# A change to a kernel

A Trainium2 kernel in raw Bass. Each change is traced through the code before it is run; then its result is given, and at the end why.

## The inputs

From the reference program:

~~~python
kernel_name = 'mk_gnn_resnorm_d4_gnn_r8_aa80c3'
~~~

The reference program's inputs, by name, type and shape:

~~~text
x: float32 [256, 768]
src: int32 [4352]
dst: int32 [4352]
edge_type_3: int32 [4352]
edge_type_34: int32 [4352]
L0_gnn_query_embs: float32 [8, 64, 768]
L0_gnn_W_rel1: float32 [3, 768, 768]
L0_gnn_W_root1: float32 [768, 768]
L0_gnn_b1: float32 [768]
L0_gnn_W_rel2: float32 [3, 768, 768]
L0_gnn_W_root2: float32 [768, 768]
L0_gnn_b2: float32 [768]
L0_gnn_Wg: float32 [768, 1536]
L0_gnn_bg: float32 [768]
L0_gnn_Wq: float32 [768, 1536]
L0_gnn_bq: float32 [768]
L1_gnn_W: float32 [768, 768]
L1_gnn_b: float32 [768]
L2_gnn_W1: float32 [3, 768, 768]
L2_gnn_q1: float32 [768, 4]
L2_gnn_k1: float32 [768, 4]
L2_gnn_b1: float32 [768]
L2_gnn_W2: float32 [3, 768, 768]
L2_gnn_q2: float32 [768, 1]
L2_gnn_k2: float32 [768, 1]
L2_gnn_b2: float32 [768]
L3_gnn_W_rel: float32 [34, 768, 768]
L3_gnn_W_root: float32 [768, 768]
L3_gnn_b_rgcn: float32 [768]
L3_gnn_W_gcn: float32 [768, 768]
L3_gnn_b_gcn: float32 [768]
~~~

## The kernel

This version passes the check below. Parts that the changes do not touch are left out, as marked.

~~~python
from contextlib import ExitStack
import concourse.bass as bass
from concourse import mybir
P = 128
F32 = mybir.dt.float32
F32R = mybir.dt.float32r
BF16 = mybir.dt.bfloat16
I32 = mybir.dt.int32
ALU = mybir.AluOpType
ACT = mybir.ActivationFunctionType
AX = mybir.AxisListType
NODES, FEAT, EDGES = 256, 768, 4352
NT = NODES // P
KC = FEAT // P
EC = EDGES // P
HALF = FEAT // 2
# ... lines 17 to 23 stand in the diff
CAP = 2 * P
THIRD = FEAT // 3
PAIRS34 = R34 // 2
CREDIT = 7
def build(nc, A):
    with ExitStack() as ctx:
        def sb(name, shape, dt=F32):
            return ctx.enter_context(nc.sbuf_tensor(name, shape, dt))
        def sem(name):
            return ctx.enter_context(nc.semaphore(name))
        PS = ctx.enter_context(nc.psum_tensor("PS", [P, 8, 512], F32))
        W = [sb(f"W{i}", [P, KC, FEAT]) for i in range(2)]
        xN, hN = sb("xN", [P, NT, FEAT]), sb("hN", [P, NT, FEAT])
        xT, hT = sb("xT", [P, KC, NODES]), sb("hT", [P, KC, NODES])
        SMALL = 16 * 11
        AI = sb("AI", [P, NT, NODES])
        base = (nc.sbuf_base + 63) // 64 * 64
        ctx.enter_context(nc.sbuf_tensor("stretch", [P, 111 * 256], F32))
        def put(name, shape, dt, at):
            return nc.alloc_sbuf_tensor_at(name, shape, dt, offset=base + int(at * 1024))
        MT = [put(f"MT{i}", [P, KC, NODES], F32, 6 * i) for i in range(2)]
        CNT = put("CNT", [P, R3, NT, NODES], F32, 12)
        NRM = put("NRM", [P, R3, NT, NODES], F32, 18)
        S1 = put("S1", [P, EC, NODES], BF16, 24)
        arena = put("arena", [P, 14848], F32, 41)
        selmem = put("selmem", [P, 3072], F32, 99)
        ident, ones = sb("ident", [P, P]), sb("ones", [P, P])
# ... lines 51 to 56 left out
        biasN = sb("biasN", [P, 6, FEAT])
# ... lines 58 to 60 left out
        RC = sb("RC", [P, 2, NODES])
        stats, mv = sb("stats", [P, NT, 2, 6]), sb("mv", [P, NT, 2])
        sd, rstd = sb("sd", [P, NT]), sb("rstd", [P, NT])
        eps = sb("eps", [P, 1])
        dinv = sb("dinv", [P, NT])
        rmax, nmax = sb("rmax", [P, 8]), sb("nmax", [P, 8])
        zsum, zinv = sb("zsum", [P, 8]), sb("zinv", [P, 8])
# ... lines 68 to 96 stand in the diff
        MS = [[put(f"M{x}{b}", [P, KC, NODES], F32R, 77 + 12 * b + 6 * i) for b in range(2)] for i, x in enumerate(("hi", "lo"))]
        XS = [put(f"X{x}", [P, NT, FEAT], F32R, 6 * i) for i, x in enumerate(("hi", "lo"))]
        BB = put("BB", [P, NT * NODES], F32R, 12)
        CT = [put(f"CT{j}", [P, NODES], F32R, 14 + j) for j in range(2)]
        YS = [[put(f"Y{x}{b}", [P, THIRD], F32R, 16 + 2 * b + i) for b in range(2)] for i, x in enumerate(("hi", "lo"))]
        OS = [put(f"OS{j}", [P, 2, NODES], BF16, 20 + j) for j in range(2)]
        OT = [put(f"OT{j}", [P, 2, P], BF16, 22 + 0.5 * j) for j in range(2)]
# ... lines 104 to 115 left out
        key_ready, rc_step = sem("key_ready"), sem("rc_step")
# ... lines 117 to 121 left out
        keys_in, x_in, q_in, small_in, out_done = (sem(n) for n in ("keys_in", "x_in", "q_in", "small_in", "out_done"))
        w_in = [sem("w_in0"), sem("w_in1")]
        qd_in = [sem("qd_in0"), sem("qd_in1")]
        w_used = sem("w_used")
        pool_step, consts = sem("pool_step"), sem("consts")
        dve_step, act_step = sem("dve_step"), sem("act_step")
        sel_ready, s1_ready, e_ready = sem("sel_ready"), sem("s1_ready"), sem("e_ready")
        cnt_summed, cnt_copied = sem("cnt_summed"), sem("cnt_copied")
# ... lines 130 to 138 stand in the diff
        h_turned, hN_ready = sem("h_turned"), sem("hN_ready")
        var_ready, sd_ready, ln_done, x_turned, xT_ready = (sem(n) for n in ("var_ready", "sd_ready", "ln_done", "x_turned", "xT_ready"))
        gcn_scaled, gcn_sum = sem("gcn_scaled"), sem("gcn_sum")
        cn_turned, cn_ready = sem("cn_turned"), sem("cn_ready")
        xr_copied, xr_turned, xrT_copied = sem("xr_copied"), sem("xr_turned"), sem("xrT_copied")
        qk_done, qk_copied, qkn_done, qkn_copied = sem("qk_done"), sem("qk_copied"), sem("qkn_done"), sem("qkn_copied")
        key_spread, score_done, max_ready, exp_done = sem("key_spread"), sem("score_done"), sem("max_ready"), sem("exp_done")
        p_ready, p_turned, pt_copied, att_sum, att_done = (sem(n) for n in ("p_ready", "p_turned", "pt_copied", "att_sum", "att_done"))
        elu_min, elu_exp = sem("elu_min"), sem("elu_exp")
        enc_done, h1_copied = sem("enc_done"), sem("h1_copied")
        run_ready, offs_done, d1_ready, c34_done, slots_ready, bad_ready, bad_summed, flag_ready, idx_ready = (
            sem(n) for n in ("run_ready", "offs_done", "d1_ready", "c34_done", "slots_ready", "bad_ready", "bad_summed",
                             "flag_ready", "idx_ready"))
        zero_out, tab_out, slot_in, sorted_out, sorted_in = (sem(n) for n in ("zero_out", "tab_out", "slot_in", "sorted_out", "sorted_in"))
        xs_hi, xs_ready, oh_ready, b_done, bb_ready, c_done, rc_max, rc_ready = (
            sem(n) for n in ("xs_hi", "xs_ready", "oh_ready", "b_done", "bb_ready", "c_done", "rc_max", "rc_ready"))
        msum_done, ms_hi, ms_ready, w_hi, w_lo, y_done, y_hi, y_ready, scat_done, ct_ready = (
            sem(n) for n in ("msum_done", "ms_hi", "ms_ready", "w_hi", "w_lo", "y_done", "y_hi", "y_ready", "scat_done", "ct_ready"))
# ... lines 157 to 166 left out
        def _(sp):
            for i, n in enumerate(("src", "dst", "t3", "t34")):
                sp.dma_start(keys[:, i, :], A[n].rearrange("(p c) -> p c", c=EC)).then_inc(keys_in, 16)
            for i in range(2):
                sp.dma_start(qT[i][:], turned(A["qT"])[:, :, i * NODES:(i + 1) * NODES]).then_inc(q_in, 16)
            for m, w in enumerate(stream):
                if m >= 2:
                    sp.wait_ge(w_used, m - 1)
                sp.dma_start(W[m % 2][:], turned(w)).then_inc(w_in[m % 2], 16)
            with sp.Fori(0, LOOP34 + 1) as i:
                for j in range(2):
                    sp.wait_ge(w_used, i * 2 + (FIRST34 + j - 1))
# ... lines 179 to 184 left out
            sp.dma_start(A["out"].rearrange("(t p) f -> p t f", p=P), xN[:]).then_inc(out_done, 16)
            sp.wait_ge(out_done, 16)
        @block.gpsimd
        def _(pool):
            steps = [0]
            def then(ins):
                steps[0] += 1
                ins.then_inc(pool_step, 1)
                pool.wait_ge(pool_step, steps[0])
            pool.dma_start(xN[:], A["x"].rearrange("(t p) f -> p t f", p=P)).then_inc(x_in, 16)
            pool.dma_start(xT[:], turned(A["xT"])).then_inc(x_in, 16)
            for i, n in enumerate(("b1", "b2", "bq")):
                pool.dma_start(biasT[:, i, :], A[n].rearrange("(p t) -> p t", t=KC)).then_inc(small_in, 16)
            for i, n in enumerate(("bg", "L1_b", "L2_b1", "L2_b2", "b_rgcn", "b_gcn")):
                pool.dma_start(biasN[:, i, :], A[n].partition_broadcast(P)).then_inc(small_in, 16)
            for t, n in ((qk1, "qk1"), (qk2, "qk2")):
                pool.dma_start(t[:], turned(A[n])).then_inc(small_in, 16)
# ... lines 202 to 216 left out
            for j in range(2):
                v = RED[64 * j:64 * j + 64]
                then(nc.gpsimd.affine_select(out=v, in_=v, compare_op=ALU.not_equal, fill=1.0, base=j,
                                             pattern=[[2, PAIRS], [-1, BN]], channel_multiplier=0))
            then(nc.gpsimd.memset(ident[:], 0.0))
            nc.gpsimd.affine_select(out=ident[:], in_=ident[:], compare_op=ALU.not_equal, fill=1.0, base=0,
                                    pattern=[[-1, P]], channel_multiplier=1).then_inc(consts, 1)
# ... lines 224 to 240 stand in the diff
            for c in range(EC):
                pool.indirect_dma_start(PAY[:, c, 1:2], None, slot_tab, bass.IndirectOffsetOnAxis(GIX[:, c:c + 1], 0)
                                        ).then_inc(slot_in, 16)
            pool.wait_ge(slot_in, 16 * EC)
            for c in range(EC):
                pool.indirect_dma_start(by_rel, bass.IndirectOffsetOnAxis(POS[:, c:c + 1], 0), PAY[:, c, :], None
                                        ).then_inc(sorted_out, 16)
            pool.wait_ge(sorted_out, 16 * EC)
            pool.dma_start(KS[:].rearrange("p a b -> p (a b)"), by_rel[0:R34 * CAP].rearrange("(p a) b -> p (a b)", p=P)).then_inc(sorted_in, 16)
            pool.dma_start(SLB[:], slot_tabb.partition_broadcast(P)).then_inc(sorted_in, 16)
        @block.tensor
        def _(pe):
            def weights(m):
                pe.wait_ge(w_in[m % 2], 16 * (m // 2 + 1))
            def natural(bank, T, Wm, first=True, last=True):
                for t in range(NT):
                    for h in range(2):
                        for k in range(KC):
                            mm = pe.matmul(PS[:, bank + 2 * t + h, 0:HALF], T[:, k, t * P:(t + 1) * P],
                                           Wm[:, k, h * HALF:(h + 1) * HALF],
                                           start=first and k == 0, stop=last and k == KC - 1)
                return mm
# ... lines 263 to 269 left out
            def counts(n, e):
                pe.wait_ge(e_ready, n + 1)
                pe.wait_ge(cnt_copied, n)
                for s in range(NT):
                    for c in range(EC):
                        mm = pe.matmul(PS[:, 4, s * NODES:(s + 1) * NODES], S1[:, c, s * P:(s + 1) * P], E[e][:, c, :],
                                       start=c == 0, stop=c == EC - 1)
                mm.then_inc(cnt_summed, 1)
            def spread_counts(n, cnt):
                pe.wait_ge(cnt_copied, n + 1)
                pe.wait_ge(nrm_ready, n)
# ... lines 281 to 293 stand in the diff
                for j in range(3):
                    if not isinstance(n, int) or n * 3 + j > 1:
                        pe.wait_ge(mt_copied, n * 3 + j - 1)
                    for kk in range(2):
# ... lines 298 to 308 left out
            def to_turned(bank, N):
                for k in range(KC):
                    for t in range(NT):
                        mm = pe.transpose(PS[:, bank + k // 2, (k % 2) * NODES + t * P:(k % 2) * NODES + (t + 1) * P],
                                          N[:, t, k::KC], ident[:])
                return mm
# ... lines 315 to 346 stand in the diff
                if g == 0:
                    pe.wait_ge(x_in, 32)
                else:
                    pe.wait_ge(gate_done, 1)
# ... lines 351 to 353 left out
                turned_product(0, srcT, W[m0 % 2], last=False).then_inc(w_used, 1)
                for r in range(R3):
                    if g == 0:
                        pe.wait_ge(nrm_ready, r + 1)
                    n = g * R3 + r
                    aggregate(n, src, NRM[:, r])
                    pe.wait_ge(mt_copied, 3 * (n + 1))
                    weights(m0 + 1 + r)
                    mm = turned_product(0, MT[n % 2], W[(m0 + 1 + r) % 2], first=False, last=r == R3 - 1)
# ... lines 363 to 369 stand in the diff
                        for c in range(EC):
                            mm = pe.matmul(PS[0:R34, 5, NODES:2 * NODES], OHB[:, :, c], E[1][:, c, :], start=c == 0, stop=c == EC - 1)
                        mm.then_inc(c34_done, 1)
                    if n == 1:
                        pe.wait_ge(bad_ready, 1)
                        pe.matmul(PS[:, 4, 0:1], ones[0:R34, :], bad[0:R34, 0:1], start=True, stop=True).then_inc(bad_summed, 1)
# ... lines 376 to 412 stand in the diff
                pe.wait_ge(qiT_copied, g + 1)
                weights(m0 + 6)
                turned_product(3, qiT, W[(m0 + 6) % 2], first=False).then_inc(w_used, 1)
                pe.wait_ge(gate_done, g + 1)
                to_natural(0, hT).then_inc(h_turned, 1)
# ... lines 418 to 424 left out
            natural(4, xT, W[m % 2]).then_inc(w_used, 1)
# ... lines 426 to 441 left out
            for l, (H, qk, T) in enumerate(((HEADS1, qk1, xT), (1, qk2, hT))):
                m0 = 16 + R3 * l
                for r in range(R3):
# ... lines 445 to 451 left out
                    natural(4 * (r % 2), T, W[m % 2]).then_inc(w_used, 1)
# ... lines 453 to 474 left out
                for h in range(H):
# ... lines 476 to 480 left out
                    for t in range(NT):
# ... lines 482 to 492 left out
                        for part in range(FEAT // H // width):
                            at = h * (FEAT // H) + part * width
# ... lines 495 to 552 left out
            def scatter(p, s, last=False):
# ... lines 554 to 557 left out
                for t in range(NT):
                    at = 3 * t + q
# ... lines 560 to 588 left out
            with pe.Else():
# ... lines 590 to 592 left out
                def relation(r, j, nxt=True, last=False):
                    if nxt:
                        counts(r + (R3 + 1), j % 2)
                    pe.wait_ge(nrm_ready, r + (R3 + 1))
# ... lines 597 to 603 left out
                    mm.then_inc(w_used, 1)
# ... lines 605 to 610 left out
                pe.wait_ge(w_used, FIRST34 + R34)
                pe.sem_inc(enc_done, 1)
# ... lines 613 to 617 left out
            natural(4, hT, W[m % 2]).then_inc(w_used, 1)
            gcn_aggregate(2)
        @block.scalar
# ... lines 621 to 639 stand in the diff
                    if r >= 2:
                        act.wait_ge(w_used, 1 + 7 * g + 1 + (r - 1))
                    mt_copy(n, n % 2)
                act.wait_ge(w_used, 7 * g + 5)
                for m in range(KC):
                    ins = nc.scalar.activation(hT[:, m, :], PS[:, m // 2, (m % 2) * NODES:(m % 2 + 1) * NODES], ACT.Relu,
# ... lines 646 to 661 stand in the diff
                act.wait_ge(w_used, 7 * g + 8)
                for m in range(KC):
                    ins = nc.scalar.activation(alphaT[:, m, :], PS[:, 3 + m // 2, (m % 2) * NODES:(m % 2 + 1) * NODES],
                                               ACT.Sigmoid, bias=biasT[:, 2, m:m + 1])
                ins.then_inc(alpha_done, 1)
            def norm_x(n):
                act.wait_ge(var_ready, n)
                nc.scalar.activation(sd[:], mv[:, :, 1], ACT.Sqrt, bias=eps[:, 0:1]).then_inc(sd_ready, 1)
            def turn_x(n):
                act.wait_ge(x_turned, n)
                nc.scalar.copy(xT[:], turned_out(0)).then_inc(xT_ready, 1)
            def scale_rows(n):
                act.wait_ge(w_used, 16 if n == 1 else FIRST34 + R34 + 1)
                if n == 1:
                    act.wait_ge(dinv_ready, 1)
                for t in range(NT):
                    ins = nc.scalar.activation(hN[:, t, :].rearrange("p (h f) -> p h f", h=2), PS[:, 4 + 2 * t:6 + 2 * t, 0:HALF],
                                               ACT.Copy, scale=dinv[:, t:t + 1])
                ins.then_inc(gcn_scaled, 1)
# ... lines 681 to 686 left out
            for l, H in enumerate((HEADS1, 1)):
                for r in range(R3):
                    act.wait_ge(w_used, 17 + l * R3 + r)
                    for t in range(NT):
                        ins = nc.scalar.copy(XR[:, r, t, :].rearrange("p (h f) -> p h f", h=2),
                                             PS[:, 4 * (r % 2) + 2 * t:4 * (r % 2) + 2 * t + 2, 0:HALF])
                    ins.then_inc(xr_copied, 1)
                act.wait_ge(qkn_copied, l + 1)
                for h in range(H):
                    act.wait_ge(key_spread, u0 // 2 + h + 1)
                    for t in range(NT):
# ... lines 698 to 700 left out
                        for r in range(R3):
                            ins = nc.scalar.activation(SC[u % 2][:, r * NODES:(r + 1) * NODES],
                                                       PS[:, 4 + r // 2, (r % 2) * NODES:(r % 2 + 1) * NODES], ACT.Identity,
                                                       bias=qkN[:, t, r, h:h + 1])
# ... lines 705 to 759 left out
            with act.If(overflow < 1):
                for part in range(1):
                    nc.scalar.copy(XS[0][:], xN[:]).then_inc(xs_hi, 1)
# ... lines 763 to 771 left out
            with act.Else():
                counts_copy(R3, A34[0])
                def relation(r, j, nxt=True):
                    if nxt:
                        act.wait_ge(nrm_ready, r + R3)
                        counts_copy(r + (R3 + 1), A34[1 - j])
                    act.wait_ge(w_used, r + (FIRST34 - 1))
# ... lines 779 to 785 left out
            nc.scalar.copy(hT[:], turned_out(4)).then_inc(hN_ready, 1)
# ... lines 787 to 789 left out
        def _(dve):
            steps = [0]
            def then(ins):
                steps[0] += 1
                ins.then_inc(dve_step, 1)
# ... lines 795 to 801 stand in the diff
            then(V.memset(eps[:], 1e-5))
            dve.wait_ge(keys_in, 64)
            then(V.tensor_copy(keyf[:], keys[:]))
# ... lines 805 to 822 stand in the diff
                                                op0=ALU.is_equal, op1=ALU.mult))
                    if r == 2:
                        dve.wait_ge(cnt_summed, 1)
                    onehot(E[r % 2], ekey[:, r % 2, :]).then_inc(e_ready, 1)
# ... lines 827 to 833 stand in the diff
            then(V.tensor_tensor(AI[:], CNT[:, 0], CNT[:, 1], ALU.add))
            then(V.tensor_tensor(AI[:], AI[:], CNT[:, 2], ALU.add))
            for s in range(NT):
                ins = V.tensor_tensor(AI[:, s, s * P:(s + 1) * P], AI[:, s, s * P:(s + 1) * P], ident[:], ALU.add)
# ... lines 838 to 843 stand in the diff
            then(V.tensor_tensor(OH, relid[:].unsqueeze(2).to_broadcast([P, R34, EC]), rel.unsqueeze(1).to_broadcast([P, R34, EC]),
                                 ALU.is_equal))
            V.tensor_copy(OHB, OH)
            then(V.memset(KEEP, 1.0))
            then(V.memset(KEEP.rearrange("p (r c) -> p r c", r=R34)[:, :, 0:1], 0.0))
            V.tensor_tensor_scan(RUN, KEEP, OH.rearrange("p r c -> p (r c)"), 0.0, ALU.mult, ALU.add).then_inc(run_ready, 1)
# ... lines 850 to 862 left out
            then(V.scalar_tensor_tensor(out=t34f[:, 2, :], in0=t34f[:, 0, :], scalar=float(CAP), in1=t34f[:, 2, :],
                                        op0=ALU.is_ge, op1=ALU.mult))
            then(V.tensor_tensor(POS[:], t34f[:, 1, :], t34f[:, 2, :], ALU.add))
            then(V.scalar_tensor_tensor(out=t34f[:, 2, :], in0=rel, scalar=float(NODES), in1=keyf[:, 1, :], op0=ALU.mult, op1=ALU.add))
# ... lines 867 to 872 stand in the diff
            then(V.tensor_tensor_scan(INCL, ones[0:R34, 0:1].to_broadcast([R34, NODES]), PRES, 0.0, ALU.mult, ALU.add))
            then(V.tensor_tensor(SLOT1, INCL, PRES, ALU.mult))
            V.tensor_copy(SLOTB, SLOT1).then_inc(slots_ready, 1)
            then(V.tensor_scalar(bad[0:R34, 0:1], INCL[:, NODES - 1:NODES], float(P), None, ALU.is_gt))
            V.scalar_tensor_tensor(out=bad[0:R34, 0:1], in0=bad[0:R34, 1:2], scalar=float(CAP), in1=bad[0:R34, 0:1],
                                   op0=ALU.is_gt, op1=ALU.add).then_inc(bad_ready, 1)
# ... lines 879 to 902 stand in the diff
                then(V.tensor_tensor(tanhT, tanhT, hT[:], ALU.subtract))
                dve.wait_ge(alpha_done, g + 1)
                then(V.tensor_tensor(tanhT, tanhT, alphaT, ALU.mult))
                V.tensor_tensor(hT[:], hT[:], tanhT, ALU.add).then_inc(gate_done, 1)
                dve.wait_ge(h_turned, g + 1)
                for t in range(NT):
                    ps = PS[:, 2 * t:2 * t + 2, :].rearrange("p b n -> p (b n)")[:, 0:FEAT].rearrange("p (k n) -> p k n", k=KC)
                    if g == 0:
                        ins = V.tensor_copy(hN[:, t, :].rearrange("p (n k) -> p k n", k=KC), ps)
                    else:
                        xv = xN[:, t, :].rearrange("p (n k) -> p k n", k=KC)
                        ins = V.tensor_tensor(xv, ps, xv, ALU.add)
                if g == 0:
                    ins.then_inc(hN_ready, 1)
                else:
                    then(ins)
            def layer_norm(n):
                for t in range(NT):
                    for h in range(2):
                        ins = V.bn_stats(stats[:, t, h, :], xN[:, t, h * HALF:(h + 1) * HALF])
                then(ins)
                for t in range(NT):
                    ins = V.bn_aggr(mv[:, t, :], stats[:, t, :, :])
                ins.then_inc(var_ready, 1)
                dve.wait_ge(sd_ready, n)
                then(V.reciprocal(rstd[:], sd[:]))
                for t in range(NT):
                    ins = V.tensor_scalar(xN[:, t, :], xN[:, t, :], mv[:, t, 0:1], rstd[:, t:t + 1], ALU.subtract, ALU.mult)
                ins.then_inc(ln_done, 1)
                dve.wait_ge(ln_done, n)
            def gcn_out(n, bias):
                then(V.tensor_tensor(xN[:], xN[:], biasN[:, bias, :].unsqueeze(1).to_broadcast([P, NT, FEAT]), ALU.add))
                dve.wait_ge(gcn_sum, n)
                for t in range(NT):
                    xv = xN[:, t, :].rearrange("p (h f) -> p h f", h=2)
                    ins = V.scalar_tensor_tensor(out=xv, in0=PS[:, 2 * t:2 * t + 2, 0:HALF], scalar=dinv[:, t:t + 1], in1=xv,
# ... lines 939 to 946 left out
            for t in range(NT):
                ins = V.tensor_copy(CN[:, t, :], PS[:, 4 + 2 * t:6 + 2 * t, :].rearrange("p b n -> p (b n)")[:, 0:FEAT])
# ... lines 949 to 952 left out
            for l, (H, bias) in enumerate(((HEADS1, 2), (1, 3))):
# ... lines 954 to 985 left out
                for h in range(H):
                    for t in range(NT):
                        c = (u0 + 2 * h + t) % 8
                        for part in range(FEAT // H // width):
                            at = h * (FEAT // H) + part * width
                            other = biasN[:, bias, at:at + width] if l == 0 else xN[:, t, at:at + width]
                            dest = hN if l == 0 else xN
                            ins = V.scalar_tensor_tensor(out=dest[:, t, at:at + width],
# ... lines 994 to 1013 left out
            def pair_onehots(p):
                dve.wait_ge(c_done, p + CREDIT)
                for j in range(2):
                    V.tensor_tensor(OS[j][:], iota1[:].unsqueeze(1).to_broadcast([P, 2, NODES]),
                                    KS[:, bass.ds(p * 4 + 2 * j, 2), 0:1].to_broadcast([P, 2, NODES]), ALU.is_equal)
                    ins = V.tensor_tensor(OT[j][:], iota1[:, 0:P].unsqueeze(1).to_broadcast([P, 2, P]),
# ... lines 1020 to 1059 left out
            def onehot34(r, rel, buf):
# ... lines 1061 to 1063 left out
                onehot(E[buf], ekey[:, buf, :]).then_inc(e_ready, 1)
            def normalise34(r, j):
                dve.wait_ge(deg_spread, r + (R3 + 1))
                V.tensor_scalar(RC[:, 0, :], PS[:, 5, 0:NODES], 1.0, None, ALU.max).then_inc(rc_step, 1)
                dve.wait_ge(rc_step, r * 2 + 1)
                V.reciprocal(RC[:, 1, :], RC[:, 0, :]).then_inc(rc_step, 1)
                dve.wait_ge(rc_step, r * 2 + 2)
                dve.wait_ge(agg_done, (r + (2 * R3 - 1)) * 3)
                V.tensor_tensor(N34[j], A34[j], RC[:, 1, :].unsqueeze(1).to_broadcast([P, NT, NODES]), ALU.mult).then_inc(nrm_ready, 1)
            dve.wait_ge(sorted_in, 32)
            overflow = dve.value_load(flag[0:1, 0:1])
            with dve.If(overflow < 1):
                for x in (rc_ready, ms_ready, y_ready):
                    dve.sem_inc(x, CREDIT)
                pair_onehots(0)
                dve.wait_ge(xs_hi, 1)
                V.tensor_tensor(XS[1][:], xN[:], XS[0][:].bitcast(F32), ALU.subtract).then_inc(xs_ready, 1)
# ... lines 1081 to 1089 left out
            with dve.Else():
                onehot(S1[:], keyf[:, 0, :]).then_inc(s1_ready, 1)
# ... lines 1092 to 1098 left out
                normalise34(R34 - 1, 1)
            dve.wait_ge(enc_done, 1)
            V.tensor_tensor(hN[:], PS[:, 0:3, :].rearrange("p b n -> p (b n)").rearrange("p (t f) -> p t f", t=NT),
                            biasN[:, 4, :].unsqueeze(1).to_broadcast([P, NT, FEAT]), ALU.add).then_inc(h1_copied, 1)
# ... lines 1103 to 1109 stand in the diff
    "WgT": ("L0_gnn_Wg", "T"), "bg": ("L0_gnn_bg", None), "WqT": ("L0_gnn_Wq", "T"), "bq": ("L0_gnn_bq", None),
    "L1_W": ("L1_gnn_W", None), "L1_b": ("L1_gnn_b", None),
    "W1": ("L2_gnn_W1", None), "qk1": (("L2_gnn_q1", "L2_gnn_k1"), "cols"), "L2_b1": ("L2_gnn_b1", None),
# ... lines 1113 to 1116 left out
def kernel(**inputs):
# ... lines 1118 to 1122 left out
    for name, (source, layout) in _IN.items():
        if layout == "cols":
            a = np.concatenate([np.asarray(inputs[n]) for n in source], axis=1)
        else:
# ... lines 1127 to 1132 stand in the diff
        arrays[f"in_{name}"] = a
        handles[name] = nc.dram_tensor(f"in_{name}", a.shape, mybir.dt.from_np(a.dtype), kind="ExternalInput").ap()
    handles["out"] = nc.dram_tensor("out", (NODES, FEAT), F32, kind="ExternalOutput").ap()
    build(nc, handles)
    r = run_bass_kernel_spmd(nc, [arrays], core_ids=[0])
    return r.results[0]["out"]
~~~

## The check

Each version is built for the chip and then run in the instruction-level simulator with its race detector on. The run must end, and the outputs must be finite and agree with the reference within bounds. A version can fail by a data race, a semaphore race, a deadlock, NaN or inf, wrong values, a read of memory that it has not written, or a refusal by the build. The simulator fills memory that was never written with NaN and refuses most reads of bytes that still belong to an earlier tile.

## Change 1, to the kernel above

~~~diff
--- before.py
+++ after.py
@@ -17,7 +17,9 @@
 BATCH, QLEN = 8, 64
 BN = NODES // BATCH
 PAIRS = BN // 2
-BLOCKS = PAIRS // 2
+GATE_B = BATCH // NT
+BLOCKS = 2 * NT * 3 * PAIRS
+UNITS = NT * 3
 R3, R34 = 3, 34
 HEADS1 = 4
 SLOPE, MASKED = 0.2, -1e30
@@ -68,29 +70,28 @@
         def view(t, at, n, dt=F32):
             v = t[:, at:at + n]
             return v if dt == F32 else v.bitcast(dt)
-        QH = view(arena, 0, 6144).rearrange("p (b f) -> p b f", b=BATCH)
-        SIG = [view(arena, 6144 + 1536 * i, 1536) for i in range(2)]
-        PRD = [view(arena, 9216 + 1536 * i, 1536) for i in range(2)]
-        QD = [view(arena, 12288 + FEAT * i, FEAT) for i in range(2)]
-        qiT = SIG[0].rearrange("p (k n) -> p k n", k=KC)
-        tanhT = SIG[1].rearrange("p (k n) -> p k n", k=KC)
-        alphaT = PRD[0].rearrange("p (k n) -> p k n", k=KC)
+        QH = [put(f"QH{x}", [P, UNITS, GATE_B, THIRD], F32R, 24 + 24 * i) for i, x in enumerate(("hi", "lo"))]
+        SIG = [view(arena, 7936 + 1024 * i, 1024) for i in range(2)]
+        PRD = [view(arena, 9984 + 1024 * i, 1024) for i in range(2)]
+        QD = [view(arena, 12032 + 1024 * i, 1024) for i in range(2)]
+        qiT, tanhT = MT[0][:], MT[1][:]
+        alphaT = view(arena, 7936, 1536).rearrange("p (k n) -> p k n", k=KC)
         qiN = hN
         qT = [MT[0], MT[1]]
-        E = [view(arena, 6144 + 4352 * i, 4352, BF16).rearrange("p (c n) -> p c n", c=EC) for i in range(2)]
+        E = [put(f"E{i}", [P, EC, NODES], BF16, 72 + 17 * i)[:] for i in range(2)]
         XR = view(arena, 0, 4608).rearrange("p (r t f) -> p r t f", r=R3, t=NT)
         XT = view(arena, 4608, 4608).rearrange("p (r k n) -> p r k n", r=R3, k=KC)
         SC = [view(arena, 9216 + 768 * i, 768) for i in range(2)]
         EX = [view(arena, 10752 + 768 * i, 768) for i in range(2)]
         PT = [view(arena, 12288 + 768 * i, 768).rearrange("p (c n) -> p c n", c=R3 * NT) for i in range(2)]
-        SEL = view(selmem, 0, 2048).rearrange("p (i m) -> p i m", i=PAIRS)
-        RED = view(selmem, 2048, 512).rearrange("p (i m) -> p i m", i=PAIRS)
+        SEL = put("SEL", [P, PAIRS, P], F32R, 96)
+        RED = view(selmem, 7 * 256, 512).rearrange("p (i m) -> p i m", i=PAIRS)
         CN = view(selmem, 0, 1536).rearrange("p (t c) -> p t c", t=NT)
         NM = view(selmem, 1536, 1536).rearrange("p (t c) -> p t c", t=NT)
-        OH = view(arena, 6144, 1156).rearrange("p (r c) -> p r c", r=R34)
-        RUN = view(arena, 7300, 1156)
-        KEEP = view(arena, 8456, 1156)
-        OHB = view(arena, 9612, 578, BF16).rearrange("p (r c) -> p r c", r=R34)
+        OH = view(arena, 7936, 1156).rearrange("p (r c) -> p r c", r=R34)
+        RUN = view(arena, 9092, 1156)
+        KEEP = view(arena, 10248, 1156)
+        OHB = view(arena, 11404, 578, BF16).rearrange("p (r c) -> p r c", r=R34)
         PRES, INCL, SLOT1 = (hN[0:R34, 0, 256 * i:256 * i + 256] for i in range(3))
         SLOTB = hN[0:R34, 1, 0:128].bitcast(BF16)
         WS = [[put(f"W{x}{q}", [P, KC, THIRD], F32R, 41 + 12 * q + 6 * i) for q in range(3)] for i, x in enumerate(("hi", "lo"))]
@@ -130,9 +131,9 @@
         deg_spread, nrm_ready = sem("deg_spread"), sem("nrm_ready")
         ai_ready, deg_summed, dinv_sd, dinv_ready = sem("ai_ready"), sem("deg_summed"), sem("dinv_sd"), sem("dinv_ready")
         agg_done, mt_copied = sem("agg_done"), sem("mt_copied")
-        qg_copied = sem("qg_copied")
+        qg_hi, qg_ready = sem("qg_hi"), sem("qg_ready")
         relu_done = sem("relu_done")
-        hg_copied = sem("hg_copied")
+        hg_hi, hg_ready = sem("hg_hi"), sem("hg_ready")
         sums_done, attn_done, prod_done, red_done = sem("sums_done"), sem("attn_done"), sem("prod_done"), sem("red_done")
         qi_copied, qi_turned, qiT_copied, tanh_done = sem("qi_copied"), sem("qi_turned"), sem("qiT_copied"), sem("tanh_done")
         alpha_done, gate_done = sem("alpha_done"), sem("gate_done")
@@ -224,17 +225,21 @@
             pool.wait_ge(slots_ready, 1)
             pool.dma_start(slot_tab.rearrange("(r n) a -> r (n a)", r=R34), SLOT1).then_inc(tab_out, 16)
             pool.dma_start(slot_tabb.rearrange("(r n) -> r n", r=R34), SLOTB).then_inc(tab_out, 16)
-            for g in range(2):
-                with pool.Fori(0, BATCH // 2) as i:
-                    for s in range(2):
-                        if g == 0:
-                            pool.wait_ge(c34_done, 1)
-                            pool.wait_ge(prod_done, i * (2 * BLOCKS) + 1)
-                        else:
-                            pool.wait_ge(prod_done, i * (2 * BLOCKS) + (g * BATCH + s - 1) * BLOCKS + 1)
-                        for j in range(2):
-                            pool.dma_start(QD[s][64 * j:64 * j + 64, :],
-                                           A["q"][bass.ds(i * (2 * QLEN) + s * QLEN, QLEN), :]).then_inc(qd_in[s], 16)
+            def queries(u, s):
+                for j in range(2):
+                    pool.dma_start(QD[s][64 * j:64 * j + 64, :], A["qU"][bass.ds(u, 1)].rearrange("a l n -> (a l) n")
+                                   ).then_inc(qd_in[s], 16)
+            pool.wait_ge(c34_done, 1)
+            for u in range(2):
+                queries(u, u)
+            with pool.Fori(1, UNITS // 2) as i:
+                for u in range(2):
+                    pool.wait_ge(prod_done, i * (2 * PAIRS) + ((u - 1) * PAIRS + 1))
+                    queries(i * 2 + u, u)
+            with pool.Fori(0, UNITS // 2) as i:
+                for u in range(2):
+                    pool.wait_ge(prod_done, i * (2 * PAIRS) + ((UNITS + u - 1) * PAIRS + 1))
+                    queries(i * 2 + u, u)
             pool.wait_ge(idx_ready, 1)
             pool.wait_ge(tab_out, 32)
             pool.wait_ge(zero_out, 16)
@@ -281,13 +286,17 @@
                 for s in range(NT):
                     mm = pe.matmul(PS[:, 5, 0:NODES], ones[:], cnt[:, s, :], start=s == 0, stop=s == NT - 1)
                 mm.then_inc(deg_spread, 1)
-            def natural3(T, Wm, first=False, last=False):
+            def natural3(T, Wm, bank=0, bias=None, first=False, last=False):
                 for t in range(NT):
                     for q in range(3):
                         at = 3 * t + q
+                        out = PS[:, bank + at // 2, (at % 2) * THIRD:(at % 2 + 1) * THIRD]
+                        if bias is not None:
+                            pe.matmul(out, ones[0:1, :], bias[0:1, q * THIRD:(q + 1) * THIRD], start=at % 2 == 0, stop=False,
+                                      skip_group_check=True)
                         for k in range(KC):
-                            mm = pe.matmul(PS[:, at // 2, (at % 2) * THIRD:(at % 2 + 1) * THIRD], T[:, k, t * P:(t + 1) * P],
-                                           Wm[:, k, q * THIRD:(q + 1) * THIRD], start=first and k == 0 and at % 2 == 0,
+                            mm = pe.matmul(out, T[:, k, t * P:(t + 1) * P], Wm[:, k, q * THIRD:(q + 1) * THIRD],
+                                           start=first and bias is None and k == 0 and at % 2 == 0,
                                            stop=last and k == KC - 1 and at % 2 == 1, skip_group_check=True)
                 return mm
             def aggregate(n, x, nrm):
@@ -315,32 +324,35 @@
             pe.sem_inc(red_done, 1)
             weights(0)
             pe.wait_ge(q_in, 32)
+            pe.wait_ge(consts, 1)
+            pe.wait_ge(small_in, SMALL)
             for i in range(2):
-                mm = natural(4 * i, qT[i], W[0])
+                mm = natural3(qT[i], W[0], bank=3 * i, bias=biasN[:, 0, :], last=True)
             mm.then_inc(w_used, 1)
-            pe.wait_ge(consts, 1)
             pe.wait_ge(s1_ready, 1)
-            pe.wait_ge(qg_copied, 2)
             for r in range(R3):
                 pe.wait_ge(e_ready, r + 1)
                 if r:
                     pe.wait_ge(cnt_copied, r)
                 for s in range(NT):
                     for c in range(EC):
-                        mm = pe.matmul(PS[:, 4, s * NODES:(s + 1) * NODES], S1[:, c, s * P:(s + 1) * P], E[r % 2][:, c, :],
+                        mm = pe.matmul(PS[:, 6, s * NODES:(s + 1) * NODES], S1[:, c, s * P:(s + 1) * P], E[r % 2][:, c, :],
                                        start=c == 0, stop=c == EC - 1)
                 mm.then_inc(cnt_summed, 1)
                 pe.wait_ge(cnt_copied, r + 1)
                 if r:
                     pe.wait_ge(nrm_ready, r)
                 for s in range(NT):
-                    mm = pe.matmul(PS[:, 5, 0:NODES], ones[:], CNT[:, r, s, :], start=s == 0, stop=s == NT - 1)
+                    mm = pe.matmul(PS[:, 7, 0:NODES], ones[:], CNT[:, r, s, :], start=s == 0, stop=s == NT - 1)
                 mm.then_inc(deg_spread, 1)
             pe.wait_ge(ai_ready, 1)
             for t in range(NT):
                 for s in range(NT):
-                    mm = pe.matmul(PS[:, 4, t:t + 1], AI[:, s, t * P:(t + 1) * P], ones[:, 0:1], start=s == 0, stop=s == NT - 1)
+                    mm = pe.matmul(PS[:, 6, t:t + 1], AI[:, s, t * P:(t + 1) * P], ones[:, 0:1], start=s == 0, stop=s == NT - 1)
             mm.then_inc(deg_summed, 1)
+            pe.wait_ge(qg_ready, BATCH)
+            pe.wait_ge(dinv_sd, 1)
+            pe.wait_ge(nrm_ready, R3)
             for g in range(2):
                 m0 = 1 + 7 * g
                 src, srcT = (xN, xT) if g == 0 else (hN, hT)
@@ -363,7 +375,6 @@
                     mm.then_inc(w_used, 1)
                     if n == 0:
                         pe.wait_ge(run_ready, 1)
-                        pe.wait_ge(dinv_sd, 1)
                         pe.matmul(PS[:, 4, 0:R34], UT[:], RUN.rearrange("p (r c) -> p r c", r=R34)[:, :, EC - 1],
                                   start=True, stop=True).then_inc(offs_done, 1)
                         pe.wait_ge(d1_ready, 1)
@@ -376,37 +387,37 @@
                 pe.wait_ge(relu_done, g + 1)
                 pe.wait_ge(flag_ready, 1)
                 weights(m0 + 4)
-                natural(4, hT, W[(m0 + 4) % 2]).then_inc(w_used, 1)
-                pe.wait_ge(hg_copied, 8 * (g + 1))
+                natural3(hT, W[(m0 + 4) % 2], bank=3, first=True, last=True).then_inc(w_used, 1)
+                pe.wait_ge(hg_ready, BATCH * (g + 1))
                 pe.wait_ge(sel_ready, 2)
-                with pe.Fori(0, NT) as t:
-                    nb0 = t * (4 * BLOCKS) + g * BATCH * BLOCKS
-                    def reduce(q):
-                        pe.wait_ge(prod_done, nb0 + (q + 2))
-                        for u in range(2):
-                            i = 2 * (q % BLOCKS) + u
-                            b = q // BLOCKS
-                            for h in range(2):
-                                mm = pe.matmul(PS[32 * b:32 * b + 32, 6 + h, 0:HALF], RED[:, i, :],
-                                               PRD[q % 2][:, u * FEAT + h * HALF:u * FEAT + (h + 1) * HALF],
-                                               start=i == 0, stop=i == PAIRS - 1)
-                        mm.then_inc(red_done, 1)
-                    for q in range(4 * BLOCKS):
-                        i0, b = 2 * (q % BLOCKS), q // BLOCKS
-                        if q >= 2 or g:
-                            pe.wait_ge(attn_done, nb0 + (q - 1))
-                        base = 3 * (q % 2)
-                        for u, lo, hi, bank, at in ((0, 0, 512, 0, 0), (0, 512, 768, 1, 0), (1, 0, 256, 1, 256), (1, 256, 768, 2, 0)):
-                            mm = pe.matmul(PS[:, base + bank, at:at + hi - lo], SEL[0:96, i0 + u, :],
-                                           QH[0:96, bass.ds(t * 4 + b, 1), lo:hi].rearrange("p a f -> p (a f)"), start=True, stop=True)
-                        mm.then_inc(sums_done, 1)
-                        if q >= 2:
-                            if q == 2:
-                                pe.wait_ge(qi_copied, t + (2 * g + 1))
-                            reduce(q - 2)
-                    reduce(4 * BLOCKS - 2)
-                    reduce(4 * BLOCKS - 1)
-                pe.wait_ge(qi_copied, 2 * g + 3)
+                def sums(u, s, i, n):
+                    if s or i >= 2 or g:
+                        pe.wait_ge(attn_done, n - 1)
+                    for b in range(GATE_B):
+                        for part in range(2):
+                            mm = pe.matmul(PS[:, 2 * (i % 2) + b // 2, (b % 2) * THIRD:(b % 2 + 1) * THIRD], SEL[0:96, i, :],
+                                           QH[part][0:96, bass.ds(u, 1), b, :].rearrange("p a f -> p (a f)"),
+                                           start=part == 0, stop=part == 1)
+                    mm.then_inc(sums_done, 1)
+                def reduce(s, i, n):
+                    pe.wait_ge(prod_done, n + 2)
+                    for b in range(GATE_B):
+                        mm = pe.matmul(PS[32 * b:32 * b + 32, 6 + s, 0:THIRD], RED[:, i, :], PRD[i % 2][:, b * THIRD:(b + 1) * THIRD],
+                                       start=i == 0, stop=i == PAIRS - 1)
+                    mm.then_inc(red_done, 1)
+                with pe.Fori(0, UNITS // 2) as u2:
+                    for c in range(2 * PAIRS):
+                        s, i = divmod(c, PAIRS)
+                        n = u2 * (2 * PAIRS) + (g * UNITS * PAIRS + c)
+                        sums(u2 * 2 + s, s, i, n)
+                        if c >= 2:
+                            s, i = divmod(c - 2, PAIRS)
+                            if i == 0:
+                                pe.wait_ge(qi_copied, u2 * 2 + (g * UNITS + s + 1))
+                            reduce(s, i, n - 2)
+                    for c in (2 * PAIRS - 2, 2 * PAIRS - 1):
+                        reduce(1, c - PAIRS, u2 * (2 * PAIRS) + (g * UNITS * PAIRS + c))
+                pe.wait_ge(qi_copied, UNITS * (g + 1) + 2)
                 to_turned(0, qiN).then_inc(qi_turned, 1)
                 weights(m0 + 5)
                 turned_product(3, hT, W[(m0 + 5) % 2], last=False).then_inc(w_used, 1)
@@ -621,19 +632,25 @@
         def _(act):
             def turned_out(bank):
                 return PS[:, bank:bank + 3, :].rearrange("p b (k n) -> p (b k) n", k=2)
-            act.wait_ge(small_in, SMALL)
-            def counts_copy(n, cnt):
+            def tiles3(bank):
+                return PS[:, bank:bank + 3, :].rearrange("p b n -> p (b n)").rearrange("p (t q f) -> p t q f", t=NT, q=3)
+            def counts_copy(n, cnt, bank=4):
                 act.wait_ge(cnt_summed, n + 1)
-                nc.scalar.copy(cnt, PS[:, 4, :].rearrange("p (s n) -> p s n", s=NT)).then_inc(cnt_copied, 1)
+                nc.scalar.copy(cnt, PS[:, bank, :].rearrange("p (s n) -> p s n", s=NT)).then_inc(cnt_copied, 1)
             def mt_copy(n, buf):
                 for j in range(3):
                     act.wait_ge(agg_done, n * 3 + (j + 1))
                     nc.scalar.copy(MT[buf][:, 2 * j:2 * j + 2, :], PS[:, 6 + j % 2, :].rearrange("p (k n) -> p k n", k=2)
                                    ).then_inc(mt_copied, 1)
             for r in range(R3):
-                counts_copy(r, CNT[:, r])
+                counts_copy(r, CNT[:, r], bank=6)
+            act.wait_ge(w_used, 1)
+            act.wait_ge(small_in, SMALL)
+            for b in range(BATCH):
+                t, c, j = b // GATE_B, b % GATE_B // 2, b % 2
+                nc.scalar.copy(QH[0][0:64, 3 * t:3 * t + 3, b % GATE_B, :], tiles3(3 * t)[64 * j:64 * j + 64, c]).then_inc(qg_hi, 1)
             act.wait_ge(deg_summed, 1)
-            nc.scalar.activation(dinv[:], PS[:, 4, 0:NT], ACT.Sqrt).then_inc(dinv_sd, 1)
+            nc.scalar.activation(dinv[:], PS[:, 6, 0:NT], ACT.Sqrt).then_inc(dinv_sd, 1)
             for g in range(2):
                 for r in range(R3):
                     n = g * R3 + r
@@ -646,16 +663,15 @@
                                                bias=biasT[:, g, m:m + 1])
                 ins.then_inc(relu_done, 1)
                 act.wait_ge(w_used, 7 * g + 6)
-                for b in range(0, BATCH, 2):
-                    q, t = b % 4, b // 4
-                    nc.scalar.copy(QH[64:96, b, :].rearrange("p (h f) -> p h f", h=2),
-                                   PS[32 * q:32 * q + 32, 4 + 2 * t:6 + 2 * t, 0:HALF]).then_inc(hg_copied, 1)
-                with act.Fori(0, BATCH * BLOCKS // 2) as i:
+                for b in range(BATCH):
+                    t, c = divmod(b, GATE_B)
+                    nc.scalar.copy(QH[0][64:96, 3 * t:3 * t + 3, c, :], tiles3(3)[32 * c:32 * c + 32, t]).then_inc(hg_hi, 1)
+                with act.Fori(0, UNITS * PAIRS // 2) as i:
                     for q in range(2):
-                        nb = i * 2 + (q + g * BATCH * BLOCKS)
-                        act.wait_ge(sums_done, nb + 1)
-                        act.wait_ge(prod_done, nb if q or g else i * 2 + 1)
-                        nc.scalar.activation(SIG[q], PS[:, 3 * q:3 * q + 3, :].rearrange("p b n -> p (b n)"), ACT.Sigmoid
+                        n = i * 2 + (q + g * UNITS * PAIRS)
+                        act.wait_ge(sums_done, n + 1)
+                        act.wait_ge(prod_done, n if q or g else i * 2 + 1)
+                        nc.scalar.activation(SIG[q], PS[:, 2 * q:2 * q + 2, :].rearrange("p b n -> p (b n)"), ACT.Sigmoid
                                              ).then_inc(attn_done, 1)
                 act.wait_ge(qiT_copied, g + 1)
                 nc.scalar.activation(tanhT, turned_out(0), ACT.Tanh).then_inc(tanh_done, 1)
@@ -795,7 +811,7 @@
                 dve.wait_ge(dve_step, steps[0])
             V = nc.vector
             dve.sem_inc(prod_done, 1)
-            dve.sem_inc(qi_copied, 1)
+            dve.sem_inc(qi_copied, 2)
             def onehot(out, key):
                 return V.tensor_tensor(out, iota1[:].unsqueeze(1).to_broadcast([P, EC, NODES]),
                                        key.unsqueeze(2).to_broadcast([P, EC, NODES]), ALU.is_equal)
@@ -805,18 +821,6 @@
             then(V.tensor_scalar(keyf[:, 0:2, :], keyf[:, 0:2, :], 1.0, None, ALU.add))
             dve.wait_ge(consts, 1)
             onehot(S1[:], keyf[:, 0, :]).then_inc(s1_ready, 1)
-            sv = SEL.rearrange("p i (j l) -> p (i j) l", j=2)
-            V.tensor_copy(sv[0:64], ident[0:64, 0:64].unsqueeze(1).to_broadcast([64, 2 * PAIRS, QLEN])).then_inc(sel_ready, 1)
-            V.tensor_copy(sv[64:96], ident[64:96, 64:96].unsqueeze(2).to_broadcast([32, 2 * PAIRS, QLEN])).then_inc(sel_ready, 1)
-            dve.wait_ge(w_used, 1)
-            dve.wait_ge(small_in, SMALL)
-            for i in range(2):
-                for t in range(NT):
-                    for j in range(2):
-                        ins = V.tensor_tensor(QH[0:64, 4 * i + 2 * t + j, :].rearrange("p (h f) -> p h f", h=2),
-                                              PS[64 * j:64 * j + 64, 4 * i + 2 * t:4 * i + 2 * t + 2, 0:HALF],
-                                              biasN[0:64, 0, :].rearrange("p (h f) -> p h f", h=2), ALU.add)
-                ins.then_inc(qg_copied, 1)
             for r in range(R3 + 1):
                 if r < R3:
                     then(V.scalar_tensor_tensor(out=ekey[:, r % 2, :], in0=keyf[:, 2, :], scalar=float(r), in1=keyf[:, 1, :],
@@ -827,7 +831,7 @@
                 if r >= 1:
                     n = r - 1
                     dve.wait_ge(deg_spread, n + 1)
-                    then(V.tensor_scalar(RC[:, 0, :], PS[:, 5, 0:NODES], 1.0, None, ALU.max))
+                    then(V.tensor_scalar(RC[:, 0, :], PS[:, 7, 0:NODES], 1.0, None, ALU.max))
                     then(V.reciprocal(RC[:, 1, :], RC[:, 0, :]))
                     V.tensor_tensor(NRM[:, n], CNT[:, n], RC[:, 1, :].unsqueeze(1).to_broadcast([P, NT, NODES]), ALU.mult
                                     ).then_inc(nrm_ready, 1)
@@ -838,6 +842,13 @@
             ins.then_inc(ai_ready, 1)
             dve.wait_ge(dinv_sd, 1)
             V.reciprocal(dinv[:], dinv[:]).then_inc(dinv_ready, 1)
+            def tiles3(bank):
+                return PS[:, bank:bank + 3, :].rearrange("p b n -> p (b n)").rearrange("p (t q f) -> p t q f", t=NT, q=3)
+            for b in range(BATCH):
+                t, c, j = b // GATE_B, b % GATE_B // 2, b % 2
+                dve.wait_ge(qg_hi, b + 1)
+                V.tensor_tensor(QH[1][0:64, 3 * t:3 * t + 3, b % GATE_B, :], tiles3(3 * t)[64 * j:64 * j + 64, c],
+                                QH[0][0:64, 3 * t:3 * t + 3, b % GATE_B, :].bitcast(F32), ALU.subtract).then_inc(qg_ready, 1)
             dve.wait_ge(cnt_summed, R3)
             onehot(E[1], keyf[:, 1, :]).then_inc(d1_ready, 1)
             rel = keyf[:, 3, :]
@@ -867,6 +878,10 @@
             then(V.tensor_scalar(GIX[:], t34f[:, 2, :], -1.0, None, ALU.add))
             V.tensor_copy(PAY[:, :, 0], keyf[:, 0, :]).then_inc(idx_ready, 1)
             dve.wait_ge(c34_done, 1)
+            sv = SEL[:].rearrange("p i (j l) -> p (i j) l", j=2)
+            V.tensor_copy(sv[0:64], ident[0:64, 0:64].unsqueeze(1).to_broadcast([64, 2 * PAIRS, QLEN])).then_inc(sel_ready, 1)
+            V.tensor_copy(sv[64:96], ident[64:96, 64:96].unsqueeze(2).to_broadcast([32, 2 * PAIRS, QLEN])).then_inc(sel_ready, 1)
+            dve.wait_ge(c34_done, 1)
             C34 = PS[0:R34, 5, NODES:2 * NODES]
             V.tensor_reduce(bad[0:R34, 1:2], C34, AX.X, ALU.add)
             then(V.tensor_scalar(PRES, C34, 0.5, None, ALU.is_gt))
@@ -879,24 +894,29 @@
             dve.wait_ge(bad_summed, 1)
             V.tensor_copy(flag[:], PS[:, 4, 0:1]).then_inc(flag_ready, 1)
             for g in range(2):
-                dve.wait_ge(w_used, 7 * g + 6)
-                for b in range(1, BATCH, 2):
-                    q, t = b % 4, b // 4
-                    V.tensor_copy(QH[64:96, b, :].rearrange("p (h f) -> p h f", h=2),
-                                  PS[32 * q:32 * q + 32, 4 + 2 * t:6 + 2 * t, 0:HALF]).then_inc(hg_copied, 1)
-                with dve.Fori(0, NT) as t:
-                    nb0 = t * (4 * BLOCKS) + g * BATCH * BLOCKS
-                    for q in range(4 * BLOCKS):
-                        b = q // BLOCKS
-                        if q % BLOCKS == 0:
-                            dve.wait_ge(qd_in[b % 2], t * 64 + (g * 4 * 32 + (b // 2 + 1) * 32))
-                        dve.wait_ge(attn_done, nb0 + (q + 1))
-                        dve.wait_ge(red_done, nb0 + q if q or g else t * (4 * BLOCKS) + 1)
-                        V.tensor_tensor(PRD[q % 2].rearrange("p (u f) -> p u f", u=2), SIG[q % 2].rearrange("p (u f) -> p u f", u=2),
-                                        QD[b % 2].unsqueeze(1).to_broadcast([P, 2, FEAT]), ALU.mult).then_inc(prod_done, 1)
-                    dve.wait_ge(red_done, nb0 + (4 * BLOCKS + 1))
-                    dve.wait_ge(tab_out, 32)
-                    V.tensor_copy(qiN[:, bass.ds(t, 1), :].rearrange("p a (h f) -> p (a h) f", h=2), PS[:, 6:8, 0:HALF]).then_inc(qi_copied, 1)
+                for b in range(BATCH):
+                    t, c = divmod(b, GATE_B)
+                    dve.wait_ge(hg_hi, BATCH * g + b + 1)
+                    V.tensor_tensor(QH[1][64:96, 3 * t:3 * t + 3, c, :], tiles3(3)[32 * c:32 * c + 32, t],
+                                    QH[0][64:96, 3 * t:3 * t + 3, c, :].bitcast(F32), ALU.subtract).then_inc(hg_ready, 1)
+                dve.wait_ge(tab_out, 32)
+                qiU = qiN[:].rearrange("p t (q f) -> p (t q) f", q=3)
+                with dve.Fori(0, UNITS // 2) as u2:
+                    n0 = u2 * (2 * PAIRS) + g * UNITS * PAIRS
+                    def copy_sum(s):
+                        dve.wait_ge(red_done, n0 + (PAIRS * (s + 1) + 1))
+                        V.tensor_copy(qiU[:, bass.ds(u2 * 2 + s, 1), :].rearrange("p a f -> p (a f)"), PS[:, 6 + s, 0:THIRD]
+                                      ).then_inc(qi_copied, 1)
+                    for c in range(2 * PAIRS):
+                        s, i = divmod(c, PAIRS)
+                        if i == 0:
+                            dve.wait_ge(qd_in[s], u2 * 32 + 32 * (g * UNITS // 2 + 1))
+                        dve.wait_ge(attn_done, n0 + (c + 1))
+                        dve.wait_ge(red_done, n0 + c if c or g else u2 * (2 * PAIRS) + 1)
+                        V.tensor_tensor(PRD[i % 2], SIG[i % 2], QD[s], ALU.mult).then_inc(prod_done, 1)
+                        if c == PAIRS + 3:
+                            copy_sum(0)
+                    copy_sum(1)
                 dve.wait_ge(qi_turned, g + 1)
                 V.tensor_copy(qiT, PS[:, 0:3, :].rearrange("p b (k n) -> p (b k) n", k=2)).then_inc(qiT_copied, 1)
                 dve.wait_ge(tanh_done, g + 1)
@@ -1103,7 +1123,7 @@
             gcn_out(2, 5)
             layer_norm(4)
 _IN = {
-    "x": ("x", None), "xT": ("x", "T"), "q": ("L0_gnn_query_embs", "rows"), "qT": ("L0_gnn_query_embs", "rowsT"),
+    "x": ("x", None), "xT": ("x", "T"), "qU": ("L0_gnn_query_embs", "units"), "qT": ("L0_gnn_query_embs", "rowsT"),
     "src": ("src", None), "dst": ("dst", None), "t3": ("edge_type_3", None), "t34": ("edge_type_34", None),
     "W_rel1": ("L0_gnn_W_rel1", None), "W_root1": ("L0_gnn_W_root1", None), "b1": ("L0_gnn_b1", None),
     "W_rel2": ("L0_gnn_W_rel2", None), "W_root2": ("L0_gnn_W_root2", None), "b2": ("L0_gnn_b2", None),
@@ -1127,6 +1147,8 @@
             a = np.asarray(inputs[source])
         if layout in ("rows", "rowsT"):
             a = a.reshape(-1, a.shape[-1])
+        if layout == "units":
+            a = a.reshape(NT, GATE_B, QLEN, 3, THIRD).transpose(0, 3, 2, 1, 4).reshape(UNITS, QLEN, GATE_B * THIRD)
         if layout in ("T", "rowsT"):
             a = a.T
         a = np.ascontiguousarray(a)
~~~

### Trace

1. Hunks in order.
 - Constants: GATE_B=4, UNITS=6, BLOCKS now 96.
 - Memory map: QH becomes an F32R hi/lo pair; SIG, PRD, QD, E, SEL, RED and OH..OHB move; qiT/tanhT alias MT; alphaT aliases SIG.
 - Semaphores qg_hi/qg_ready and hg_hi/hg_ready replace the copied ones.
 - Pool: query loads go by unit.
 - PE: natural3 gains bank and bias; counts use banks 6 and 7; new sums/reduce loop.
 - Scalar: hi copies, SIG over two banks.
 - Vector: lo subtractions, later SEL, new product loop.
 - Host: the `qU` layout.

2. Map in KiB inside the 111 KiB stretch. QH hi is 6·4·256·4 = 24 KiB at 24..48, lo 48..72. Arena word 7936 is 41+31 = 72. SIG 72..80, PRD 80..88, QD 88..96, SEL (8 KiB) 96..104, RED 106..108, E[0] 72..89, E[1] 89..106. OH, RUN, KEEP and OHB end at word 11982, below 88. Everything fits; the overlaps need ordering.

3. QH hi overlaps S1 (24..41). Scalar writes it only after `counts_copy(2)`, which waited for cnt_summed 3, the last shown S1 matmul before the gate. OH overlaps E[0]; Vector waits `cnt_summed, R3` first. QD overlaps E[1]; Pool waits c34_done. SEL overlaps E[1]; Vector also waits c34_done before writing `sv`, and PE waits sel_ready 2. SIG and PRD cover OH, RUN and OHB, whose PE readers precede c34_done, and sums begin after flag_ready. Ordered.

4. Do the MT aliases get overwritten early? qiT is written after qi_turned, later on PE than every MT read. The Trainium skill's tensor page says matmuls complete in program order. tanhT follows qiT_copied. In g=1, mt_copy n=3 writes MT[1] after agg_done 10, which PE reaches after `gate_done, 1`, hence after Vector read tanhT. n=4 writes MT[0] after the qiT matmuls. alphaT sits on SIG, and the next SIG write also lies behind gate_done. Closed.

5. natural3 with bias: at=0 starts bank 0; at=1 has no start, and its columns have cleared bits, so the bias matmul overwrites and the k matmuls add. at=2 starts bank 1, at=3 (t=1) shares it, at=4 starts bank 2, at=5 shares it. ones and biasN are written before use: PE now waits consts 1 and small_in 176 = 11·16, and Pool issues those without waiting on PE. Callers in left-out lines are not judged.

6. Banks 6 and 7 in the prologue. Counts write bank 6 with cnt_copied waits, degrees bank 7 with nrm_ready waits. AI sums reuse bank 6 after cnt_copied 3. Before aggregate uses 6/7 PE waits dinv_sd 1 and nrm_ready 3. turned_product on 0..2 waits qg_ready 8, which follows all qg_hi.

7. Can Scalar hi copies and Vector lo reads hit one bank and quadrant together? The PSUM page of the Trainium skill says read with read also collides. For qg, b=0 and b=2 both touch bank 1, partitions 0..63. Vector, however, first waits `dinv_sd, 1`, and Scalar issues that activation after all eight copies, in a FIFO queue. Ordered.

8. Same question for hg: t=0 covers bank 3 and half of 4, t=1 half of 4 and bank 5. b and b+4 share bank 4 in quadrant c. Vector b=0 starts after hg_hi 1; Scalar b=4 has no wait on Vector. Neighbouring b use different quadrants. With 768 elements, Scalar takes about 0.78 us and Vector about 0.93 us, so Vector's b=0..3 end near 1.7, 2.6, 3.6, 4.5 us while Scalar's b=4..7 start near 3.1, 3.9, 4.7, 5.5 us. No overlap in time, and both only read PSUM; nothing formally orders them. A residual risk, not a data hazard.

9. Sums and reduce. sums n reuses the pair of n-2, needing attn_done n-1. For g=0, c=0 and 1 skip the wait; at u2=1, n=32, the previous trip's tail reduce waited prod_done 33, so attention 31 is over. Reduce waits prod_done n+2, with one initial increment: exact. qi_copied starts at 2: u2=0 waits 1 and 2, u2=1 waits 3 and 4 (copies of units 0 and 1), u2=2 waits 5 and 6; final 8 and 14. Exact.

10. Vector product: red_done n frees PRD of n-2. copy_sum(0) at c=19 waits n0+17, reached when reduce 15 ends; c=19 has already demanded n0+19. copy_sum(1) waits n0+33, met by the tail reduces, which need only products already issued. Scalar for q=0, g=0 waits prod_done 2i+1, product n-1, whose attention is earlier. No cycle.

11. Query loads: unit 2 waits prod_done 32-16+1=17, unit 0's products. Unit 5 waits 65, unit 3's. Second loop, unit 6 waits 81 (unit 4), unit 11 waits 64+96+1=161 (unit 9). qd_in wants 32, 64, 96, then 128..192 per slot; each unit gives two DMAs of 16. Exact.

12. Indices: batch b maps to i=b//4, tile c=b%4//2, half j, and tiles3 offsets are at·256, matching natural3. Node rows 32c of tile t go to QH[64:96, 3t+q, c]. `qU` is (t,q), l, (batch,f), matching SIG columns b·256. qiU's (t q) f view restores natural order. qiN rows overlap PRES/SLOTB, guarded by `tab_out, 32`.

13. Legality: SEL, QH hi and QH lo are written as F32R by their producers, and SEL is 0/1, so hi plus lo keeps precision. Each lo subtraction has one PSUM input. sums write 256 columns inside one bank; each start clears only bits of finished neighbours. QH hi/lo g=1 rewrites follow w_used 13, behind the g=0 sums.

14. Forecast: no failing place follows from the printed lines. The riskiest new access is QH hi over S1, closed by `act.wait_ge(cnt_summed, n + 1)` at n=2; the unordered hg bank reads leave some doubt. A pass is expected.

Verdict before the run: it passes the check (chance of passing: 82 in 100).

### Result

The version failed with a data race.

~~~text
PsumBankConflict: PSUM bank conflict (core 0): DVE READ(PS) and the earlier Activation READ(PS) both use PSUM bank 4, partitions 0-31, and nothing orders them: the earlier instruction is Activation instruction #32 and engine DVE is only synchronized with Activation instructions through #28.
Prior Instruction I-4710 : ACT TensorCopy out=[dt.float32r@QHhi_56_set+396288:[[6144, 32], [1024, 3], [1, 256]]] in=[dt.float32@PS_set+2304:[[4096, 32], [1, 768]]]  update:S[hg_hi]++1
Current Instruction I-5358 : DVE TensorTensor wait:S[hg_hi]>=1 out=[dt.float32r@QHlo_57_set+393216:[[6144, 32], [1024, 3], [1, 256]]] in=[dt.float32@PS_set+1536:[[4096, 32], [1, 768]], dt.float32@QHhi_56_set+393216:[[6144, 32], [1024, 3], [1, 256]]] op=AluOpType.subtract  update:S[hg_ready]++1
~~~

## Trying a fix

Step 8 found it: Vector's subtraction `b=0` waits only `hg_hi>=1`, instruction #28, while Activation #32 is copy `b=4`, also reading bank 4, partitions 0-31. Each of `b=0..3` must wait for copy `b+4`; step 7 clears the qg twin through `dinv_sd`.

~~~diff
--- before.py
+++ after.py
@@ -897,5 +897,5 @@
                 for b in range(BATCH):
                     t, c = divmod(b, GATE_B)
-                    dve.wait_ge(hg_hi, BATCH * g + b + 1)
+                    dve.wait_ge(hg_hi, BATCH * g + min(b + GATE_B + 1, BATCH))
                     V.tensor_tensor(QH[1][64:96, 3 * t:3 * t + 3, c, :], tiles3(3)[32 * c:32 * c + 32, t],
                                     QH[0][64:96, 3 * t:3 * t + 3, c, :].bitcast(F32), ALU.subtract).then_inc(hg_ready, 1)
~~~

The waits become 5, 6, 7 and then 8 in the first pass and 13 to 16 in the second, so both Scalar readers of a bank 4 quadrant finish before Vector reads it. Scalar's eight copies wait on none of that pass's subtractions, so no cycle appears, and the hi data is still covered. The remaining risk is a second fault that this early stop hid, in the new gate loop or in left-out code sharing the moved memory. Chance of passing: 80 in 100.

The patched version failed with a data race.

~~~text
RaceCondition: Single-core race (core 0)
WRITE(SLB_84) without proper synchronization with prior op READ(QHhi_56) which is PE instruction #2955, but this WRITE is only synchronized with PE instructions through #2774. The current op is SDMA packets on SWDGE queue 0 (qPoolDynamic) engines 0,1,2,3,4,5,6,7,8,9,10,11,12,13,14,15 (#109 on engine 0).
Prior Instruction I-2306 :  PE Matmult wait:S[attn_done]>=R[PE_tmp_2298] out=[dt.float32@PS_set+1024:[[4096, 128], [1, 256]]] in=[dt.float32r@QHhi_56_set:R[PE_tmp_2045][[6144, 96], [1, 256]], dt.float32r@SEL_60_set+1920:[[2048, 96], [1, 128]]] start_tensor_calc=True stop_tensor_calc=False tile_size=(128, 128) tile_position=(0, 0) 
[cut]
~~~

### A second try, on top of the first

The bank conflict is gone; a fault it hid now shows. Pool's `SLB` load, SWDGE packet #109 on engine 0, writes bytes of `QHhi_56` that PE #2955, a gate sum, reads; Pool knows PE only through #2774. Pool's last printed link to the gate is `prod_done` 161, for unit 11's queries; the waits on `slot_in` and `sorted_out` count its own DMAs. Sums for n up to 191 remain. The `SLB` address is left out, likely the old `S1` range at 24 KiB; the change set this off by putting `QHhi` at 24..48, where `QH` had begun at 41. Pool must wait for all 2·6·16 = 192 increments of `sums_done`, each on a sum's last matmul. The wait goes before the `KS` load, so both table loads are covered while the sorting stays overlapped.

~~~diff
--- before.py
+++ after.py
@@ -252,4 +252,5 @@
                                         ).then_inc(sorted_out, 16)
             pool.wait_ge(sorted_out, 16 * EC)
+            pool.wait_ge(sums_done, 2 * UNITS * PAIRS)
             pool.dma_start(KS[:].rearrange("p a b -> p (a b)"), by_rel[0:R34 * CAP].rearrange("(p a) b -> p (a b)", p=P)).then_inc(sorted_in, 16)
             pool.dma_start(SLB[:], slot_tabb.partition_broadcast(P)).then_inc(sorted_in, 16)
~~~

`sums_done` reaches 192 at the last matmul of n=191, so no `QHhi` read is open when `SLB` is written; the fills of `QHhi` and Vector's reads of it precede those sums through `qg_ready` and `hg_ready`. All query loads are issued before the wait, and the printed waits on `sorted_in` follow both gates, so no cycle appears. The remaining risk is another overlap of moved memory in left-out code. Chance of passing: 80 in 100.

The patched version passed the check.

The passing run confirms that the bank 4 pair and the `SLB` write are now ordered (not run on a chip). Both faults are cured. Vector's first subtractions now wait for later Scalar copies. The `KS` load, issued before the `SLB` load and not named by the message, also waits for the sums. "Each of `b=0..3` must wait for copy `b+4`" is too strong: a Scalar wait on `hg_ready` would order the pair too. "Likely the old `S1` range" guesses at a left-out line. If the guess holds, the 34·256 BF16 values of `SLB`, 17 KiB, end at 41 KiB. They then reach only the first block of `QHhi[:, 4]`, which starts at 40 KiB and is last read by the sum n=175. A wait for 176 increments would then do, so "Pool must wait for all 2·6·16 = 192 increments" is stricter than that range needs.

## Why change 1 failed

The Trainium skill's PSUM page gives the first rule: two engines may not access one bank and quadrant at once, reads included; it measures wrong data and `PSUM_COLLISION` on trn2. A chip is harmed if the reads overlap; no chip run shows how often. Before the change Scalar copied even `b` and Vector odd `b`, in different quadrants.

Second rule: a DMA may overwrite bytes that compute instructions read only after the last of them is known to be done.

The trace in hindsight. Step 8 found the first pair and then let it go: "No overlap in time, and both only read PSUM; nothing formally orders them. A residual risk, not a data hazard." It let estimated durations count as order, although step 7 had just cited the rule that such reads collide. Step 7's own case was rightly closed.

The second fault escaped step 3. It named `S1` among the printed allocations that `QH` hi overlaps, but never asked where `SLB`, whose allocation is left out, lies. The printed load of `SLB` and the waits before it could have raised the question: step 11 had counted Pool's last gate wait as 161, which leaves the sums of units 10 and 11 open.

Step 14 carried both errors on. It called `QH` hi over `S1` the riskiest access and took it as closed, ranked the hg reads below it, and called for a pass. A recount of the semaphore values in steps 9 to 11 finds no error. Step 1 misstates one constant: `BLOCKS = 2 * NT * 3 * PAIRS` is 2·2·3·16 = 192, not 96; no later step of the trace rests on it.

To carry over. When two engines access the same PSUM banks, list each instruction's bank and quadrant and require that semaphores, directly or through a chain, order every pair on different engines that shares both. That includes a later read of the leading engine that crosses into a bank the follower still reads. Estimated durations do not close such a pair. When a buffer moves, also check every later writer whose address is not in view, DMAs above all: find what its waits cover and see whether that includes the last read of the bytes it overwrites.
